# Hand-synchronised five-engine decoder block: sliding-window attention, causal cross-attention and 2:4-sparse FFN, with the next batch's projections interleaved

A Trainium2 kernel in raw Bass, reviewed for correctness before it was run.

## The reference

~~~python
import numpy as np
import jax
import jax.numpy as jnp
def _softmax(x, axis=-1):
    return jax.nn.softmax(x, axis=axis)
def _gelu(x):
    return jax.nn.gelu(x, approximate=True)
def _silu(x):
    return jax.nn.silu(x)
def _sigmoid(x):
    return jax.nn.sigmoid(x)
def _layernorm(x, axis=-1, eps=1e-05):
    m = jnp.mean(x, axis=axis, keepdims=True)
    v = jnp.var(x, axis=axis, keepdims=True)
    return (x - m) / jnp.sqrt(v + eps)
def _scatter_add(tgt, idx, src, axis=0):
    return tgt.at[idx].add(src)
def _segment_sum(src, seg, n):
    return jax.ops.segment_sum(src, seg, n)
kernel_name = 'mk_decoder_preln_d1_seqx_r8_1f55f2'
def setup_inputs(seed: int=0):
    np.random.seed(seed)
    _w = jnp.asarray
    def _rec_inputs():
        import jax
        import jax.numpy as jnp
        _rk = jax.random.key(seed)
        x = 7.22e-05 + 1 * jax.random.normal(jax.random.fold_in(_rk, 1), (4, 256, 256), jnp.float32)
        _lenS = 256 - jax.random.randint(jax.random.fold_in(_rk, 7), (4,), 0, max(1, 256 // 4) + 1, jnp.int32)
        _lenS2 = 1601 - jax.random.randint(jax.random.fold_in(_rk, 8), (4,), 0, max(1, 1601 // 4) + 1, jnp.int32)
        _ctx_512P = jax.random.normal(jax.random.fold_in(_rk, 11), (4, 16, 64), jnp.float32)
        _ctx_512c = jax.random.dirichlet(jax.random.fold_in(_rk, 511), 0.3 * jnp.ones((16,), jnp.float32), (4, 1601))
        _ctx_512t = jnp.einsum('bsk,bkd->bsd', _ctx_512c, _ctx_512P)
        _ctx_512t = _ctx_512t * jax.lax.rsqrt(jnp.mean(jnp.square(_ctx_512t)) + 1e-12) * 0.953939
        ctx_512 = -0.000514642 + 1.00011 * (_ctx_512t + 0.3 * jax.random.normal(jax.random.fold_in(_rk, 611), (4, 1601, 64), jnp.float32))
        return (x, ctx_512)
    x, ctx_512 = _rec_inputs()
    def _L0_attn_setup():
        import jax, jax.numpy as jnp
        import numpy as np
        H = 32
        KV = 8
        D = 64
        WIN = 64
        BASE = 10000.0
        def _rope_tables(S):
            inv_freq = 1.0 / BASE ** (jnp.arange(0, D, 2, dtype=jnp.float32) / D)
            t = jnp.arange(S, dtype=jnp.float32)
            freqs = t[:, None] * inv_freq[None, :]
            emb = jnp.concatenate([freqs, freqs], axis=-1)
            return (jnp.cos(emb)[:, None, :], jnp.sin(emb)[:, None, :])
        def _rotate_half(u):
            return jnp.concatenate([-u[..., D // 2:], u[..., :D // 2]], axis=-1)
        key = jax.random.key(seed)
        ks = jax.random.split(key, 5)
        B, S, DIM = (2, 256, 256)
        x = jax.random.normal(ks[0], (B, S, DIM), dtype=jnp.float32)
        wq = jax.random.normal(ks[1], (H * D, DIM), dtype=jnp.float32) * 0.02
        wk = jax.random.normal(ks[2], (KV * D, DIM), dtype=jnp.float32) * 0.02
        wv = jax.random.normal(ks[3], (KV * D, DIM), dtype=jnp.float32) * 0.02
        wo = jax.random.normal(ks[4], (DIM, H * D), dtype=jnp.float32) * 0.02
        return {'x': x, 'wq': wq, 'wk': wk, 'wv': wv, 'wo': wo}
    _L0_attn_all = _L0_attn_setup()
    _L0_attn_in = {k: v for k, v in _L0_attn_all.items() if k in ('wq', 'wk', 'wv', 'wo')}
    del _L0_attn_all
    def _L0_xattn_setup():
        import jax, jax.numpy as jnp
        import numpy as np
        B, S, H, NH, L = (2, 256, 256, 16, 64)
        HD = H // NH
        key = jax.random.key(seed)
        k1, k2, k3, k4, k5 = jax.random.split(key, 5)
        scale = 0.02
        return {'q': jax.random.normal(k1, (B, S, H), dtype=jnp.float32), 'latent_kv': jax.random.normal(k2, (B, S, L), dtype=jnp.float32), 'Wq': jax.random.normal(k3, (H, H), dtype=jnp.float32) * scale, 'Wkv_expand': jax.random.normal(k4, (2 * H, L), dtype=jnp.float32) * scale, 'Wout': jax.random.normal(k5, (H, H), dtype=jnp.float32) * scale}
    _L0_xattn_all = _L0_xattn_setup()
    _L0_xattn_in = {k: v for k, v in _L0_xattn_all.items() if k in ('Wq', 'Wkv_expand', 'Wout')}
    del _L0_xattn_all
    def _L0_ffn_setup():
        import jax, jax.numpy as jnp
        import numpy as np
        def _sparsify_2to4(h):
            B, S, I = h.shape
            g = h.reshape(B, S, I // 4, 4)
            a = jnp.abs(g)
            _, idx = jax.lax.top_k(a, 2)
            pos = jnp.arange(4)
            mask = (pos == idx[..., 0:1]) | (pos == idx[..., 1:2])
            return (g * mask.astype(g.dtype)).reshape(B, S, I)
        key = jax.random.key(seed)
        k1, k2, k3, k4 = jax.random.split(key, 4)
        B, S, H, I = (4, 256, 256, 1024)
        x = jax.random.normal(k1, (B, S, H), dtype=jnp.float32)
        w_gate = jax.random.normal(k2, (H, I), dtype=jnp.float32) / np.sqrt(H)
        w_up = jax.random.normal(k3, (H, I), dtype=jnp.float32) / np.sqrt(H)
        w_down = jax.random.normal(k4, (I, H), dtype=jnp.float32) / np.sqrt(I)
        return {'x': x, 'w_gate': w_gate, 'w_up': w_up, 'w_down': w_down}
    _L0_ffn_all = _L0_ffn_setup()
    _L0_ffn_in = {k: v for k, v in _L0_ffn_all.items() if k in ('w_gate', 'w_up', 'w_down')}
    del _L0_ffn_all
    return {'x': x, 'ctx_512': ctx_512, 'L0_attn_wq': _L0_attn_in['wq'], 'L0_attn_wk': _L0_attn_in['wk'], 'L0_attn_wv': _L0_attn_in['wv'], 'L0_attn_wo': _L0_attn_in['wo'], 'L0_xattn_Wq': _L0_xattn_in['Wq'], 'L0_xattn_Wkv_expand': _L0_xattn_in['Wkv_expand'], 'L0_xattn_Wout': _L0_xattn_in['Wout'], 'L0_ffn_w_gate': _L0_ffn_in['w_gate'], 'L0_ffn_w_up': _L0_ffn_in['w_up'], 'L0_ffn_w_down': _L0_ffn_in['w_down']}
def reference(x, ctx_512, L0_attn_wq, L0_attn_wk, L0_attn_wv, L0_attn_wo, L0_xattn_Wq, L0_xattn_Wkv_expand, L0_xattn_Wout, L0_ffn_w_gate, L0_ffn_w_up, L0_ffn_w_down):
    import jax
    import jax.numpy as jnp
    def _L0_attn_ref(x, wq, wk, wv, wo):
        import jax, jax.numpy as jnp
        import numpy as np
        H = 32
        KV = 8
        D = 64
        WIN = 64
        BASE = 10000.0
        def _rope_tables(S):
            inv_freq = 1.0 / BASE ** (jnp.arange(0, D, 2, dtype=jnp.float32) / D)
            t = jnp.arange(S, dtype=jnp.float32)
            freqs = t[:, None] * inv_freq[None, :]
            emb = jnp.concatenate([freqs, freqs], axis=-1)
            return (jnp.cos(emb)[:, None, :], jnp.sin(emb)[:, None, :])
        def _rotate_half(u):
            return jnp.concatenate([-u[..., D // 2:], u[..., :D // 2]], axis=-1)
        B, S, _ = x.shape
        q = (x @ wq.T).reshape(B, S, H, D)
        k = (x @ wk.T).reshape(B, S, KV, D)
        v = (x @ wv.T).reshape(B, S, KV, D)
        cos, sin = _rope_tables(S)
        q = q * cos + _rotate_half(q) * sin
        k = k * cos + _rotate_half(k) * sin
        q = q.transpose(0, 2, 1, 3)
        k = jnp.repeat(k.transpose(0, 2, 1, 3), H // KV, axis=1)
        v = jnp.repeat(v.transpose(0, 2, 1, 3), H // KV, axis=1)
        scale = 1.0 / jnp.sqrt(jnp.float32(D))
        scores = jnp.einsum('bhqd,bhkd->bhqk', q, k) * scale
        i = jnp.arange(S)[:, None]
        j = jnp.arange(S)[None, :]
        window_mask = jnp.abs(i - j) > WIN // 2
        causal_mask = j > i
        masked = window_mask | causal_mask
        scores = jnp.where(masked[None, None], -jnp.inf, scores)
        attn = jax.nn.softmax(scores, axis=-1)
        out = jnp.einsum('bhqk,bhkd->bhqd', attn, v)
        out = out.transpose(0, 2, 1, 3).reshape(B, S, H * D)
        return out @ wo.T
    def _L0_xattn_ref(q, latent_kv, Wq, Wkv_expand, Wout):
        import jax, jax.numpy as jnp
        import numpy as np
        B, S, H, NH, L = (2, 256, 256, 16, 64)
        HD = H // NH
        b, sq, _ = q.shape
        sk = latent_kv.shape[1]
        qp = q @ Wq.T
        kv = latent_kv @ Wkv_expand.T
        k, v = jnp.split(kv, 2, axis=-1)
        qh = qp.reshape(b, sq, NH, HD).transpose(0, 2, 1, 3)
        kh = k.reshape(b, sk, NH, HD).transpose(0, 2, 1, 3)
        vh = v.reshape(b, sk, NH, HD).transpose(0, 2, 1, 3)
        inv_sqrt_d = 1.0 / jnp.sqrt(jnp.float32(HD))
        scores = jnp.einsum('bhqd,bhkd->bhqk', qh, kh) * inv_sqrt_d
        causal = jnp.tril(jnp.ones((sq, sk), dtype=bool))
        scores = jnp.where(causal, scores, jnp.finfo(scores.dtype).min)
        attn = jax.nn.softmax(scores, axis=-1)
        out = jnp.einsum('bhqk,bhkd->bhqd', attn, vh)
        out = out.transpose(0, 2, 1, 3).reshape(b, sq, H)
        return out @ Wout.T
    def _L0_ffn_ref(x, w_gate, w_up, w_down):
        import jax, jax.numpy as jnp
        import numpy as np
        def _sparsify_2to4(h):
            B, S, I = h.shape
            g = h.reshape(B, S, I // 4, 4)
            a = jnp.abs(g)
            _, idx = jax.lax.top_k(a, 2)
            pos = jnp.arange(4)
            mask = (pos == idx[..., 0:1]) | (pos == idx[..., 1:2])
            return (g * mask.astype(g.dtype)).reshape(B, S, I)
        h = jax.nn.silu(jnp.einsum('bsh,hi->bsi', x, w_gate)) * jnp.einsum('bsh,hi->bsi', x, w_up)
        h_sparse = _sparsify_2to4(h)
        return jnp.einsum('bsi,ih->bsh', h_sparse, w_down)
    x = x + _L0_attn_ref(_layernorm(x, axis=-1), L0_attn_wq, L0_attn_wk, L0_attn_wv, L0_attn_wo)
    x = x + _L0_xattn_ref(_layernorm(x, axis=-1), ctx_512, L0_xattn_Wq, L0_xattn_Wkv_expand, L0_xattn_Wout)
    x = x + _L0_ffn_ref(_layernorm(x, axis=-1), L0_ffn_w_gate, L0_ffn_w_up, L0_ffn_w_down)
    return x
_drawn_inputs = setup_inputs
def setup_inputs(seed=0):
    import zlib
    import numpy as np
    out = dict(_drawn_inputs(seed))
    spreads = {}
    factors = {'L0_attn_wq': 4.545, 'L0_attn_wk': 4.394, 'L0_xattn_Wq': 41.962}
    for name, (base, spread) in spreads.items():
        noise = np.random.default_rng([zlib.crc32(name.encode()), seed]).standard_normal(out[name].shape)
        drawn = base * np.exp(spread * noise) if base else spread * noise
        out[name] = jnp.asarray(drawn.astype(out[name].dtype))
    for name, factor in factors.items():
        out[name] = (out[name] * factor).astype(out[name].dtype)
    return out
~~~

## The kernel

A first version; none has passed the check yet.

The kernel runs the whole pre-norm decoder layer for four batches with explicit semaphores. A three-bank PSUM ring carries every projection in a fixed order, while dedicated banks serve scores, transposed probabilities and attention outputs. Each batch's loop also normalises and projects the next batch's x, so that PE has work while softmax units are in flight. Window and cross attention use block-diagonal K and V, so each unit fills a whole bank. Additive masks enter PSUM through an identity matmul.

~~~python
from contextlib import ExitStack
import numpy as np
import concourse.bass as bass
from concourse import mybir
ALU = mybir.AluOpType
ACT = mybir.ActivationFunctionType
AX = mybir.AxisListType
F32 = mybir.dt.float32
BF16 = mybir.dt.bfloat16
P = 128
B, S, D = 4, 256, 256
KT = D // P
TT = S // P
H, KV, HD = 32, 8, 64
R = H // KV
HALF = HD // 2
WIN = 32
QB = 32
NQB = S // QB
WK = QB + WIN
PAIRS = KV // 2
GROUPS = KV // 4
QG = GROUPS * R
RG = QG + GROUPS
XH, XD, L = 16, 16, 64
HG = XH * XD // P
HPT = P // XD
XU0, XU1 = 4, 8
XU = XU0 + XU1
UNITS = NQB + XU
FF = 1024
FC = FF // (4 * P)
EPS = 1e-5
MASKED = -1.0e37
LAG_T, LAG_V = 2, 3
ND = 4
BANK_S, BANK_PT, BANK_O, BANK_M = 0, 2, 4, 5
NM = 3
FIRST_USES = ["ln1", "k0", "k1", "v0", "v1"] + [f"q{g}" for g in range(QG)]
USES = (["ln1", "k2", "v2", "wo", "k0", "k1", "v0", "ln2", "v1", "q2", "q0", "q1", "q2n",
         "out", "q3", "q4", "q5", "ln3", "q6", "q7"]
        + [f"{w}{c}{j}" for c in range(FC) for j in range(2) for w in ("gate", "up")]
        + ["down"])
QNAME = ["q0", "q1", "q2n", "q3", "q4", "q5", "q6", "q7"]
FIRST_USES = ["ln1", "k0", "k1", "v0", "v1"] + QNAME
LAST_USES = [u for u in USES if u not in FIRST_USES]
def ring_use(name, b):
    if b is None:
        n = FIRST_USES.index(name)
        return n % NM, n // NM
    last = isinstance(b, int) and b == B - 1
    n = (LAST_USES if last else USES).index(name)
    before = len([m for m in range(len(FIRST_USES)) if m % NM == n % NM])
    per = len([m for m in range(len(USES)) if m % NM == n % NM])
    return n % NM, b * per + (before + n // NM)
def pool_sums(n):
    batches, m = divmod(n, RG)
    return batches * (4 * GROUPS + 2 * QG) + (4 * m if m <= GROUPS else 4 * GROUPS + 2 * (m - GROUPS))
def build(nc, x, ctxT, wqk, wv, wo, xwq, xwk, xwv, xwo, wgu, wd, trig, masks, ident, rowmask, out):
    es = ExitStack()
    with es:
        def sb(name, shape, dt=F32):
            return es.enter_context(nc.sbuf_tensor(name, shape, dt))
        def sem(name):
            return es.enter_context(nc.semaphore(name))
        wqk_sb = sb("wqk_sb", [P, KT, RG, 2, P])
        wv_sb = sb("wv_sb", [P, KT, KV * HD])
        wo_sb = sb("wo_sb", [P, PAIRS, R, D])
        xwq_sb = sb("xwq_sb", [P, KT, D])
        xwk_sb = sb("xwk_sb", [L, D])
        xwv_sb = sb("xwv_sb", [L, D])
        xwo_sb = sb("xwo_sb", [P, HG, D])
        wgu_sb = sb("wgu_sb", [P, KT, 2, FC * 4, P])
        wd_sb = sb("wd_sb", [P, FC * 4, D])
        trig_sb = sb("trig_sb", [P, 3, S])
        mask_sb = sb("mask_sb", [P, 4, 512], BF16)
        ident_sb = sb("ident_sb", [P, P])
        ident_bf = sb("ident_bf", [P, P], BF16)
        rowmask_sb = sb("rowmask_sb", [P, HPT])
        power = sb("power", [P, TT])
        x_ln = sb("x_ln", [P, TT, D])
        x_res = sb("x_res", [P, TT, D])
        x1 = sb("x1", [P, TT, D])
        x2 = sb("x2", [P, TT, D])
        y = sb("y", [P, TT, D])
        stats = sb("stats", [P, 3, TT, 6])
        moments = sb("moments", [P, 3, TT, 2])
        vareps = sb("vareps", [P, 3, TT])
        rstd = sb("rstd", [P, 3, TT])
        xn = sb("xn", [P, 3, TT, D])
        xnT = sb("xnT", [P, 3, KT, S])
        rope = sb("rope", [P, 2, 2, 2, S])
        qs = sb("qs", [P, PAIRS, S, R])
        qs_rows = qs[:].rearrange("p c s r -> p c (s r)")
        kd = sb("kd", [P, PAIRS, 2, WIN + S])
        vb = sb("vb", [P, NQB, PAIRS, 2 * HD])
        prob = sb("prob", [P, ND, 512])
        mx = sb("mx", [P, ND, 8])
        total = sb("total", [P, ND, 8])
        inv = sb("inv", [P, ND, 8])
        pT = sb("pT", [P, 2, 512])
        ctx_sb = sb("ctx_sb", [L, S])
        k2T = sb("k2T", [P, HG, S])
        k2d = sb("k2d", [P, HG, HPT, S])
        v2z = sb("v2z", [P, TT, XH, 2 * XD])
        q2T = sb("q2T", [P, HG, S])
        o2T = sb("o2T", [P, HG, S])
        hidden = sb("hidden", [P, FC, 4, S])
        mask_f = hidden[:].rearrange("p c j s -> p (c j s)").rearrange("p (m n) -> p m n", m=4)
        mag = sb("mag", [P, 4, S])
        beats = sb("beats", [P, 6, S], BF16)
        part = sb("part", [P, 4, S], BF16)
        wins = sb("wins", [P, 4, S], BF16)
        ps = es.enter_context(nc.psum_tensor("ps", [P, 8, 512], F32))
        s_const = sem("s_const")
        s_wqk = sem("s_wqk")
        s_wv = sem("s_wv")
        s_wrest = [sem(f"s_w{n}") for n in ("wo", "xattn", "gu", "d")]
        s_wo, s_xw, s_wgu, s_wd = s_wrest
        s_xln = sem("s_xln")
        s_xres = sem("s_xres")
        s_ctx = sem("s_ctx")
        s_zero = sem("s_zero")
        s_cbf = sem("s_cbf")
        s_filled = [sem(f"s_filled{k}") for k in range(NM)]
        s_drained = [sem(f"s_drained{k}") for k in range(NM)]
        s_stats = sem("s_stats")
        s_mom = sem("s_mom")
        s_var = sem("s_var")
        s_rstd = sem("s_rstd")
        s_xn = sem("s_xn")
        s_addP = sem("s_addP")
        s_addV = sem("s_addV")
        s_score = sem("s_score")
        s_max = sem("s_max")
        s_sub = sem("s_sub")
        s_exp = sem("s_exp")
        s_sum = sem("s_sum")
        s_inv = sem("s_inv")
        s_norm = sem("s_norm")
        s_tr = sem("s_tr")
        s_pT = sem("s_pT")
        s_av = sem("s_av")
        s_oT = sem("s_oT")
        s_k2a = sem("s_k2a")
        s_k2p = sem("s_k2p")
        s_o2T = sem("s_o2T")
        s_mag = sem("s_mag")
        s_beats = sem("s_beats")
        s_part = sem("s_part")
        s_wins = sem("s_wins")
        s_kept = sem("s_kept")
        s_out = sem("s_out")
        def bank(name, b):
            k, _ = ring_use(name, b)
            return ps[:, BANK_M + k, :]
        def half_banks(name, b):
            return bank(name, b).rearrange("p (t n) -> p t n", t=2)
        def wait_filled(eng, name, b):
            k, n = ring_use(name, b)
            eng.wait_ge(s_filled[k], n + 1)
        def wait_drained(eng, name, b):
            k, n = ring_use(name, b)
            eng.wait_ge(s_drained[k], n + 1)
        def wait_before(eng, name, b):
            wait_drained(eng, name, b - 1 if not isinstance(b, int) or b else None)
        def filled(name, b):
            return s_filled[ring_use(name, b)[0]]
        def drained(name, b):
            return s_drained[ring_use(name, b)[0]]
        block = es.enter_context(nc.Block())
        @block.sync
        def _(sp):
            def load_x(b):
                return x[b].rearrange("(t p) d -> p t d", p=P)
            sp.dma_start(x_ln[:], load_x(0)).then_inc(s_xln, 16)
            sp.dma_start(ident_sb[:], ident).then_inc(s_const, 16)
            for g in (QG, QG + 1):
                sp.dma_start(wqk_sb[:, :, g], wqk[:, :, g]).then_inc(s_wqk, 16)
            sp.dma_start(trig_sb[:], trig).then_inc(s_const, 16)
            sp.dma_start(wv_sb[:], wv).then_inc(s_wv, 16)
            for g in range(0, QG, 4):
                sp.dma_start(wqk_sb[:, :, g:g + 4], wqk[:, :, g:g + 4]).then_inc(s_wqk, 16)
            sp.dma_start(mask_f, masks).then_inc(s_const, 16)
            sp.dma_start(rowmask_sb[:], rowmask).then_inc(s_const, 16)
            sp.dma_start(x_res[:], load_x(0)).then_inc(s_xres, 16)
            sp.dma_start(ctx_sb[:], ctxT[0]).then_inc(s_ctx, 16)
            sp.dma_start(xwk_sb[:], xwk).then_inc(s_xw, 16)
            sp.dma_start(xwv_sb[:], xwv).then_inc(s_xw, 16)
            sp.dma_start(wo_sb[:], wo).then_inc(s_wo, 16)
            sp.dma_start(xwq_sb[:], xwq).then_inc(s_xw, 16)
            sp.dma_start(xwo_sb[:], xwo).then_inc(s_xw, 16)
            sp.dma_start(wgu_sb[:], wgu).then_inc(s_wgu, 16)
            sp.dma_start(wd_sb[:], wd).then_inc(s_wd, 16)
            for b in range(B):
                if b + 1 < B:
                    sp.wait_ge(s_xn, 3 * b - 1 if b else 1)
                    sp.dma_start(x_ln[:], load_x(b + 1)).then_inc(s_xln, 16)
                    wait_drained(sp, "wo", b)
                    sp.dma_start(x_res[:], load_x(b + 1)).then_inc(s_xres, 16)
                    wait_filled(sp, "v2", b)
                    sp.dma_start(ctx_sb[:], ctxT[b + 1]).then_inc(s_ctx, 16)
                wait_drained(sp, "down", b)
                sp.dma_start(out[b].rearrange("(t p) d -> p t d", p=P), y[:]).then_inc(s_out, 16)
            sp.wait_ge(s_out, 16 * B)
        @block.tensor
        def _(pe):
            def claim(name, b):
                k, n = ring_use(name, b)
                if not (isinstance(n, int) and n == 0):
                    pe.wait_ge(s_drained[k], n)
            def transpose_norm(name, b, which, n):
                claim(name, b)
                pe.wait_ge(s_xn, n)
                o = half_banks(name, b)
                for k in range(KT):
                    for t in range(TT):
                        mm = pe.transpose(o[:, k, t * P:(t + 1) * P], xn[:, which, t, k * P:(k + 1) * P],
                                          ident_sb[:])
                mm.then_inc(filled(name, b), 1)
            def rope_group(name, b, g):
                claim(name, b)
                o = half_banks(name, b)
                for half in range(2):
                    for k in range(KT):
                        mm = pe.matmul(o[:, half, :], wqk_sb[:, k, g, half, :], xnT[:, 0, k, :],
                                       start=(k == 0), stop=(k == KT - 1))
                mm.then_inc(filled(name, b), 1)
            def v_tile(name, b, t):
                claim(name, b)
                for k in range(KT):
                    mm = pe.matmul(bank(name, b), xnT[:, 0, k, t * P:(t + 1) * P], wv_sb[:, k, :],
                                   start=(k == 0), stop=(k == KT - 1))
                mm.then_inc(filled(name, b), 1)
            def unit_scores(b, i):
                u = UNITS * b + i
                if not (isinstance(b, int) and u < 2):
                    pe.wait_ge(s_sub, u - 1)
                o = ps[:, BANK_S + i % 2, :]
                if i < NQB:
                    if i == 0:
                        pe.wait_ge(s_addP, pool_sums(RG) * (b + 1))
                        pe.wait_ge(s_addV, RG * (b + 1))
                    pe.matmul(o, ident_bf[:], mask_sb[:, 0 if i == 0 else 1, :], start=True, stop=False,
                              skip_group_check=True)
                    for p in range(PAIRS):
                        mm = pe.matmul(o[:, p * P:(p + 1) * P], qs_rows[:, p, i * P:(i + 1) * P],
                                       kd[:, p, :, i * QB:i * QB + WK], start=False, stop=(p == PAIRS - 1),
                                       skip_group_check=True)
                else:
                    j = i - NQB
                    if j == 0:
                        wait_drained(pe, "q2", b)
                        pe.wait_ge(s_k2a, b + 1)
                    if j == XU0 // HG:
                        pe.wait_ge(s_k2p, b + 1)
                    tile = 0 if j < XU0 else 1
                    n = 4 if tile == 0 else 2
                    h0 = j * 4 if tile == 0 else (j - XU0) * 2
                    pe.matmul(o, ident_bf[:], mask_sb[:, 2 + tile, :], start=True, stop=False,
                              skip_group_check=True)
                    mm = pe.matmul(o, q2T[:, h0 // HPT, tile * P:(tile + 1) * P],
                                   k2d[:, h0 // HPT, h0 % HPT:h0 % HPT + n, 0:(tile + 1) * P],
                                   start=False, stop=True, skip_group_check=True)
                mm.then_inc(s_score, 1)
            def unit_transpose(b, i):
                u = UNITS * b + i
                pe.wait_ge(s_norm, u + 1)
                if not (isinstance(b, int) and u < 2):
                    pe.wait_ge(s_pT, u - 1)
                for c in range(4):
                    mm = pe.transpose(ps[:, BANK_PT + i % 2, c * P:(c + 1) * P],
                                      prob[:, i % ND, c * P:(c + 1) * P], ident_sb[:])
                mm.then_inc(s_tr, 1)
            def unit_values(b, i):
                u = UNITS * b + i
                pe.wait_ge(s_pT, u + 1)
                pT_i = pT[:, i % 2, :].rearrange("p (c n) -> p c n", c=4)
                if i < NQB:
                    if i == 0:
                        wait_before(pe, "v0", b)
                        wait_before(pe, "v1", b)
                        if not (isinstance(b, int) and b == 0):
                            pe.wait_ge(s_o2T, b)
                    else:
                        pe.wait_ge(s_oT, NQB * b + i)
                    for p in range(PAIRS):
                        mm = pe.matmul(ps[:, BANK_O, p * P:(p + 1) * P], vb[:, i, p, :], pT_i[:, p, :],
                                       start=True, stop=True)
                else:
                    j = i - NQB
                    if j == 0:
                        wait_drained(pe, "v2", b)
                        pe.wait_ge(s_oT, NQB * (b + 1))
                    tile = 0 if j < XU0 else 1
                    h0 = j * 4 if tile == 0 else (j - XU0) * 2
                    for pair in range(2 - tile):
                        quad = (h0 + 2 * pair) % HPT // 2
                        o = ps[32 * quad:32 * quad + 32, BANK_O, :].rearrange("p (g s) -> p g s", g=HG)
                        n = 0
                        for h in range(2):
                            for kt in range(tile + 1):
                                c = (2 * pair + h) if tile == 0 else 2 * h + kt
                                mm = pe.matmul(o[:, h0 // HPT, tile * P:(tile + 1) * P],
                                               v2z[:, kt, h0 + 2 * pair + h, :], pT_i[:, c, :],
                                               start=(n == 0), stop=(n == 2 * (tile + 1) - 1))
                                n += 1
                mm.then_inc(s_av, 1)
            def window_out(b, t):
                if t == 0:
                    claim("wo", b)
                pe.wait_ge(s_oT, NQB * b + NQB // TT * (t + 1))
                n = 0
                for p in range(PAIRS):
                    for r in range(R):
                        mm = pe.matmul(half_banks("wo", b)[:, t, :], qs[:, p, t * P:(t + 1) * P, r],
                                       wo_sb[:, p, r, :], start=(n == 0), stop=(n == H // 2 - 1))
                        n += 1
                if t == TT - 1:
                    mm.then_inc(filled("wo", b), 1)
            def latent_kv(b):
                pe.wait_ge(s_ctx, 16 * (b + 1))
                claim("k2", b)
                for g in range(HG):
                    mm = pe.matmul(half_banks("k2", b)[:, g, :], xwk_sb[:, g * P:(g + 1) * P], ctx_sb[:],
                                   start=True, stop=True)
                mm.then_inc(filled("k2", b), 1)
                claim("v2", b)
                for t in range(TT):
                    mm = pe.matmul(half_banks("v2", b)[:, t, :], ctx_sb[:, t * P:(t + 1) * P], xwv_sb[:],
                                   start=True, stop=True)
                mm.then_inc(filled("v2", b), 1)
            def cross_q(b):
                claim("q2", b)
                wait_drained(pe, "ln2", b)
                for g in range(HG):
                    for k in range(KT):
                        mm = pe.matmul(half_banks("q2", b)[:, g, :], xwq_sb[:, k, g * P:(g + 1) * P],
                                       xnT[:, 1, k, :], start=(k == 0), stop=(k == KT - 1))
                mm.then_inc(filled("q2", b), 1)
            def cross_out(b):
                claim("out", b)
                pe.wait_ge(s_o2T, b + 1)
                for t in range(TT):
                    for g in range(HG):
                        mm = pe.matmul(half_banks("out", b)[:, t, :], o2T[:, g, t * P:(t + 1) * P],
                                       xwo_sb[:, g, :], start=(g == 0), stop=(g == HG - 1))
                mm.then_inc(filled("out", b), 1)
            def gate_up(b, c, j):
                for w, name in enumerate(("gate", "up")):
                    use = f"{name}{c}{j}"
                    claim(use, b)
                    for m in range(2):
                        for k in range(KT):
                            mm = pe.matmul(half_banks(use, b)[:, m, :], wgu_sb[:, k, w, c * 4 + 2 * j + m, :],
                                           xnT[:, 2, k, :], start=(k == 0), stop=(k == KT - 1))
                    mm.then_inc(filled(use, b), 1)
            def down(b, c):
                if c == 0:
                    claim("down", b)
                pe.wait_ge(s_kept, FC * b + c + 1)
                for t in range(TT):
                    for j in range(4):
                        mm = pe.matmul(half_banks("down", b)[:, t, :], hidden[:, c, j, t * P:(t + 1) * P],
                                       wd_sb[:, c * 4 + j, :], start=(c == 0 and t == 0 and j == 0),
                                       stop=(c == FC - 1 and j == 3), skip_group_check=True)
                if c == FC - 1:
                    mm.then_inc(filled("down", b), 1)
            def batch(b, more):
                for i in range(NQB + LAG_V):
                    if i < NQB:
                        unit_scores(b, i)
                    if i == 3 and more:
                        transpose_norm("ln1", b, 0, 3 * (b + 1) + 1 - 2)
                    if i == NQB:
                        latent_kv(b)
                    if LAG_T <= i < NQB + LAG_T:
                        unit_transpose(b, i - LAG_T)
                    if i == NQB + 2:
                        window_out(b, 0)
                    if i >= LAG_V:
                        unit_values(b, i - LAG_V)
                window_out(b, 1)
                if more:
                    wait_drained(pe, "ln1", b)
                    rope_group("k0", b, QG)
                    rope_group("k1", b, QG + 1)
                    v_tile("v0", b, 0)
                transpose_norm("ln2", b, 1, 3 * b + (3 if more else 2))
                if more:
                    v_tile("v1", b, 1)
                cross_q(b)
                for i in range(XU + LAG_V):
                    if i < XU:
                        unit_scores(b, NQB + i)
                    if i >= XU and more:
                        rope_group(QNAME[i - XU], b, i - XU)
                    if LAG_T <= i < XU + LAG_T:
                        unit_transpose(b, NQB + i - LAG_T)
                    if i >= LAG_V:
                        unit_values(b, NQB + i - LAG_V)
                cross_out(b)
                if more:
                    for g in range(3, 6):
                        rope_group(QNAME[g], b, g)
                transpose_norm("ln3", b, 2, 3 * b + (4 if more else 3))
                if more:
                    for g in range(6, QG):
                        rope_group(QNAME[g], b, g)
                wait_drained(pe, "ln3", b)
                for c in range(FC):
                    for j in range(2):
                        gate_up(b, c, j)
                for c in range(FC):
                    down(b, c)
            pe.wait_ge(s_const, 16 * 4)
            transpose_norm("ln1", None, 0, 1)
            wait_drained(pe, "ln1", None)
            pe.wait_ge(s_wqk, 16 * (GROUPS + 2))
            rope_group("k0", None, QG)
            rope_group("k1", None, QG + 1)
            pe.wait_ge(s_wv, 16)
            v_tile("v0", None, 0)
            v_tile("v1", None, 1)
            for g in range(QG):
                rope_group(QNAME[g], None, g)
            pe.wait_ge(s_cbf, 2)
            pe.wait_ge(s_zero, 3)
            pe.wait_ge(s_wo, 16)
            pe.wait_ge(s_xw, 16 * 4)
            pe.wait_ge(s_wgu, 16)
            pe.wait_ge(s_wd, 16)
            for b in range(B):
                batch(b, b + 1 < B)
        @block.vector
        def _(dve):
            def layer_norm(src, which, n):
                for t in range(TT):
                    ins = dve.bn_stats(stats[:, which, t, :], src[:, t, :])
                ins.then_inc(s_stats, 1)
                dve.wait_ge(s_stats, n)
                for t in range(TT):
                    ins = dve.bn_aggr(moments[:, which, t, :], stats[:, which, t, :])
                ins.then_inc(s_mom, 1)
                dve.wait_ge(s_mom, n)
                dve.tensor_scalar(vareps[:, which, :], moments[:, which, :, 1], EPS, None,
                                  ALU.add).then_inc(s_var, 1)
                dve.wait_ge(s_rstd, n)
                for t in range(TT):
                    ins = dve.tensor_scalar(xn[:, which, t, :], src[:, t, :], moments[:, which, t, 0:1],
                                            rstd[:, which, t:t + 1], ALU.subtract, ALU.mult)
                ins.then_inc(s_xn, 1)
            def rope_group(name, b, g, n):
                wait_filled(dve, name, b)
                if n > 2:
                    dve.wait_ge(s_addP, pool_sums(n - 2))
                src = half_banks(name, b)
                ring = (n - 1) % 2
                cos, sin = rope[:, ring, 0], rope[:, ring, 1]
                dve.tensor_tensor(cos, src, trig_sb[:, 0:1, :].broadcast_to([P, 2, S]), ALU.mult)
                dve.tensor_tensor(sin, src, trig_sb[:, 1:3, :], ALU.mult)\
                   .then_inc(drained(name, b), 1)
            def rope_sums(name, b, g, n):
                wait_drained(dve, name, b)
                ring = (n - 1) % 2
                cos, sin = rope[:, ring, 0], rope[:, ring, 1]
                if g < QG:
                    G, r = g // R, g % R
                    for up in range(2):
                        rows = slice(64 * up, 64 * up + 64)
                        ins = dve.tensor_tensor(qs[64:128, 2 * G + up, :, r], cos[rows, 1, :], sin[rows, 0, :],
                                                ALU.add)
                else:
                    G = g - QG
                    for i in range(4):
                        rows = slice(32 * i, 32 * i + 32)
                        to = 64 + 32 * (i % 2)
                        ins = dve.tensor_tensor(kd[to:to + 32, 2 * G + i // 2, i % 2, WIN:], cos[rows, 1, :],
                                                sin[rows, 0, :], ALU.add)
                ins.then_inc(s_addV, 1)
            def unit_shape(i):
                return dict(g=8 if i < NQB else (4 if i - NQB < XU0 else 2))
            def unit_max(b, i):
                u = UNITS * b + i
                g = unit_shape(i)["g"]
                src = ps[:, BANK_S + i % 2, :].rearrange("p (g k) -> p g k", g=g)
                dve.wait_ge(s_score, u + 1)
                dve.tensor_reduce(mx[:, i % ND, 0:g], src, AX.X, ALU.max).then_inc(s_max, 1)
                dve.wait_ge(s_max, u + 1)
                if not (isinstance(b, int) and u < ND):
                    dve.wait_ge(s_tr, u - ND + 1)
                dve.tensor_tensor(prob[:, i % ND, :].rearrange("p (g k) -> p g k", g=g), src,
                                  mx[:, i % ND, 0:g].unsqueeze(2).broadcast_to([P, g, 512 // g]),
                                  ALU.subtract).then_inc(s_sub, 1)
            def unit_sum(b, i):
                u = UNITS * b + i
                g = unit_shape(i)["g"]
                dve.wait_ge(s_exp, u + 1)
                dve.tensor_reduce(total[:, i % ND, 0:g], prob[:, i % ND, :].rearrange("p (g k) -> p g k", g=g),
                                  AX.X, ALU.add).then_inc(s_sum, 1)
                dve.wait_ge(s_sum, u + 1)
                if not (isinstance(b, int) and u < ND):
                    dve.wait_ge(s_norm, u - ND + 1)
                dve.reciprocal(inv[:, i % ND, 0:g], total[:, i % ND, 0:g]).then_inc(s_inv, 1)
            def chunk_values(b, c, j):
                wait_filled(dve, f"up{c}{j}", b)
                wait_drained(dve, f"gate{c}{j}", b)
                h = hidden[:, c, 2 * j:2 * j + 2, :]
                dve.tensor_tensor(h, h, half_banks(f"up{c}{j}", b), ALU.mult)\
                   .then_inc(drained(f"up{c}{j}", b), 1)
            def sparsify(b, c):
                n = FC * b + c + 1
                dve.wait_ge(s_mag, n)
                dve.tensor_tensor(beats[:, 0:2, :], mag[:, 0::2, :], mag[:, 1::2, :], ALU.is_ge)
                dve.tensor_tensor(beats[:, 2:4, :], mag[:, 0:2, :], mag[:, 2:4, :], ALU.is_ge)
                dve.tensor_tensor(beats[:, 4, :], mag[:, 0, :], mag[:, 3, :], ALU.is_ge)
                dve.tensor_tensor(beats[:, 5, :], mag[:, 1, :], mag[:, 2, :], ALU.is_ge).then_inc(s_beats, 1)
                dve.wait_ge(s_beats, n)
                b01, b23, b02, b13, b03, b12 = (beats[:, k, :] for k in range(6))
                dve.tensor_tensor(part[:, 0:2, :], beats[:, 2:4, :], beats[:, 4:6, :], ALU.add)
                dve.tensor_tensor(part[:, 2, :], b02, b12, ALU.add)
                dve.tensor_tensor(part[:, 3, :], b13, b03, ALU.add).then_inc(s_part, 1)
                dve.wait_ge(s_part, n)
                dve.tensor_tensor(wins[:, 0, :], part[:, 0, :], b01, ALU.add)
                dve.tensor_tensor(wins[:, 1, :], part[:, 1, :], b01, ALU.subtract)
                dve.tensor_tensor(wins[:, 2, :], b23, part[:, 2, :], ALU.subtract)
                dve.tensor_tensor(wins[:, 3, :], part[:, 3, :], b23, ALU.add).then_inc(s_wins, 1)
                dve.wait_ge(s_wins, n)
                for j, (op, least) in enumerate(((ALU.is_ge, 2.0), (ALU.is_ge, 1.0), (ALU.is_ge, 0.0),
                                                 (ALU.is_le, 1.0))):
                    ins = dve.scalar_tensor_tensor(hidden[:, c, j, :], wins[:, j, :], least, hidden[:, c, j, :],
                                                   op, ALU.mult)
                ins.then_inc(s_kept, 1)
            def add_out(b):
                wait_filled(dve, "down", b)
                if not (isinstance(b, int) and b == 0):
                    dve.wait_ge(s_out, 16 * b)
                dve.tensor_tensor(y[:], half_banks("down", b), x2[:], ALU.add)\
                   .then_inc(drained("down", b), 1)
            def batch(b, more):
                for i in range(NQB + 1):
                    if i < NQB:
                        unit_max(b, i)
                    if i >= 1:
                        unit_sum(b, i - 1)
                    if i == 1 and more:
                        dve.wait_ge(s_xln, 16 * (b + 2))
                        layer_norm(x_ln, 0, 3 * b + 2)
                wait_filled(dve, "wo", b)
                dve.wait_ge(s_xres, 16 * (b + 1))
                dve.tensor_tensor(x1[:], half_banks("wo", b), x_res[:], ALU.add)\
                   .then_inc(drained("wo", b), 1)
                wait_drained(dve, "wo", b)
                layer_norm(x1, 1, 3 * b + (3 if more else 2))
                n = RG * (b + 1)
                if more:
                    for g in range(GROUPS):
                        rope_group(f"k{g}", b, QG + g, n + g + 1)
                        rope_sums(f"k{g}", b, QG + g, n + g + 1)
                for i in range(XU + 1):
                    if i < XU:
                        unit_max(b, NQB + i)
                    if i >= 1:
                        unit_sum(b, NQB + i - 1)
                if more:
                    for g in range(3):
                        rope_group(QNAME[g], b, g, n + GROUPS + g + 1)
                        rope_sums(QNAME[g], b, g, n + GROUPS + g + 1)
                wait_filled(dve, "out", b)
                dve.tensor_tensor(x2[:], half_banks("out", b), x1[:], ALU.add)\
                   .then_inc(drained("out", b), 1)
                wait_drained(dve, "out", b)
                layer_norm(x2, 2, 3 * b + (4 if more else 3))
                if more:
                    for g in range(3, QG):
                        rope_group(QNAME[g], b, g, n + GROUPS + g + 1)
                        rope_sums(QNAME[g], b, g, n + GROUPS + g + 1)
                for c in range(FC):
                    for j in range(2):
                        chunk_values(b, c, j)
                    sparsify(b, c)
                add_out(b)
            dve.memset(power[:], -0.5).then_inc(s_zero, 1)
            dve.wait_ge(s_xln, 16)
            layer_norm(x_ln, 0, 1)
            dve.memset(v2z[:], 0.0).then_inc(s_zero, 1)
            dve.wait_ge(s_const, 16 * 4)
            dve.tensor_copy(ident_bf[:], ident_sb[:]).then_inc(s_cbf, 1)
            dve.wait_ge(s_zero, 3)
            for g in range(GROUPS):
                rope_group(f"k{g}", None, QG + g, g + 1)
                rope_sums(f"k{g}", None, QG + g, g + 1)
            dve.tensor_copy(mask_sb[:], mask_f).then_inc(s_cbf, 1)
            for g in range(QG):
                rope_group(QNAME[g], None, g, GROUPS + g + 1)
                rope_sums(QNAME[g], None, g, GROUPS + g + 1)
            for b in range(B):
                batch(b, b + 1 < B)
        @block.gpsimd
        def _(pool):
            def inverse_root(which, n):
                pool.wait_ge(s_var, n)
                pool.tensor_tensor(rstd[:, which, :], vareps[:, which, :], power[:], ALU.pow).then_inc(s_rstd, 1)
            def rope_sums(name, b, g, n):
                wait_drained(pool, name, b)
                ring = (n - 1) % 2
                cos, sin = rope[:, ring, 0], rope[:, ring, 1]
                done = pool_sums(n - 1)
                if g < QG:
                    G, r = g // R, g % R
                    for up in range(2):
                        if done + up:
                            pool.wait_ge(s_addP, done + up)
                        rows = slice(64 * up, 64 * up + 64)
                        pool.tensor_tensor(qs[0:64, 2 * G + up, :, r], cos[rows, 0, :], sin[rows, 1, :],
                                           ALU.add).then_inc(s_addP, 1)
                else:
                    G = g - QG
                    for i in range(4):
                        if done + i:
                            pool.wait_ge(s_addP, done + i)
                        rows = slice(32 * i, 32 * i + 32)
                        to = 32 * (i % 2)
                        pool.tensor_tensor(kd[to:to + 32, 2 * G + i // 2, i % 2, WIN:], cos[rows, 0, :],
                                           sin[rows, 1, :], ALU.add).then_inc(s_addP, 1)
            def unit_norm(b, i):
                u = UNITS * b + i
                g = 8 if i < NQB else (4 if i - NQB < XU0 else 2)
                pool.wait_ge(s_inv, u + 1)
                p = prob[:, i % ND, :].rearrange("p (g k) -> p g k", g=g)
                pool.tensor_tensor(p, p, inv[:, i % ND, 0:g].unsqueeze(2).broadcast_to([P, g, 512 // g]),
                                   ALU.mult).then_inc(s_norm, 1)
            def batch(b, more):
                pool.wait_ge(s_addP, pool_sums(RG) * (b + 1))
                for i in range(NQB):
                    if i == 1 and more:
                        inverse_root(0, 3 * b + 2)
                    unit_norm(b, i)
                inverse_root(1, 3 * b + (3 if more else 2))
                wait_drained(pool, "k2", b)
                for h in range(HPT):
                    ins = pool.tensor_scalar(k2d[:, 1, h, :], k2T[:, 1, :], rowmask_sb[:, h:h + 1], None, ALU.mult)
                ins.then_inc(s_k2p, 1)
                n = RG * (b + 1)
                if more:
                    pool.wait_ge(s_k2p, b + 1)
                    for g in range(GROUPS):
                        rope_sums(f"k{g}", b, QG + g, n + g + 1)
                    pool.wait_ge(s_addP, pool_sums(RG) * (b + 1) + pool_sums(GROUPS))
                for i in range(XU):
                    unit_norm(b, NQB + i)
                if more:
                    pool.wait_ge(s_norm, UNITS * (b + 1))
                    for g in range(3):
                        rope_sums(QNAME[g], b, g, n + GROUPS + g + 1)
                    pool.wait_ge(s_addP, pool_sums(RG) * (b + 1) + pool_sums(GROUPS + 3))
                inverse_root(2, 3 * b + (4 if more else 3))
                if more:
                    pool.wait_ge(s_rstd, 3 * b + 4)
                    for g in range(3, QG):
                        rope_sums(QNAME[g], b, g, n + GROUPS + g + 1)
            pool.wait_ge(s_zero, 1)
            inverse_root(0, 1)
            pool.memset(kd[:], 0.0)
            pool.memset(vb[:], 0.0).then_inc(s_zero, 1)
            pool.wait_ge(s_zero, 3)
            pool.wait_ge(s_const, 16 * 4)
            for g in range(GROUPS):
                rope_sums(f"k{g}", None, QG + g, g + 1)
            for g in range(QG):
                rope_sums(QNAME[g], None, g, GROUPS + g + 1)
            for b in range(B):
                batch(b, b + 1 < B)
        @block.scalar
        def _(act):
            def copy_norm(name, b, which):
                wait_filled(act, name, b)
                act.activation(xnT[:, which], half_banks(name, b), ACT.Copy)\
                   .then_inc(drained(name, b), 1)
            def v_blocks(name, b, t):
                wait_filled(act, name, b)
                src = bank(name, b).rearrange("p (c e d) -> p c e d", c=PAIRS, e=2)
                for q in range(P // QB):
                    u = P // QB * t + q
                    for e in range(2):
                        for own in range(2):
                            if u + 1 - own >= NQB:
                                continue
                            to = 64 * e + WIN * own
                            ins = act.activation(vb[to:to + QB, u + 1 - own, :, e * HD:(e + 1) * HD],
                                                 src[q * QB:(q + 1) * QB, :, e, :], ACT.Copy)
                ins.then_inc(drained(name, b), 1)
            def unit_exp(b, i):
                u = UNITS * b + i
                act.wait_ge(s_sub, u + 1)
                p = prob[:, i % ND, :]
                act.activation(p, p, ACT.Exp, scale=float((HD if i < NQB else XD) ** -0.5)).then_inc(s_exp, 1)
            def unit_pT(b, i):
                u = UNITS * b + i
                act.wait_ge(s_tr, u + 1)
                if not (isinstance(b, int) and u < 2):
                    act.wait_ge(s_av, u - 1)
                act.activation(pT[:, i % 2, :], ps[:, BANK_PT + i % 2, :], ACT.Copy).then_inc(s_pT, 1)
            def unit_out(b, i):
                act.wait_ge(s_av, UNITS * b + i + 1)
                act.activation(qs_rows[:, :, i * P:(i + 1) * P],
                               ps[:, BANK_O, :].rearrange("p (c n) -> p c n", c=PAIRS), ACT.Copy).then_inc(s_oT, 1)
            def latent_kv(b):
                wait_filled(act, "k2", b)
                act.activation(k2T[:], half_banks("k2", b), ACT.Copy)\
                   .then_inc(drained("k2", b), 1)
                wait_filled(act, "v2", b)
                src = half_banks("v2", b).rearrange("p t (h e d) -> p t h e d", h=XH // 2, e=2)
                for e in range(2):
                    for t in range(TT):
                        ins = act.activation(v2z[:, t, e::2, e * XD:(e + 1) * XD], src[:, t, :, e, :], ACT.Copy)
                ins.then_inc(drained("v2", b), 1)
            def batch(b, more):
                for i in range(NQB + LAG_V):
                    if i < NQB:
                        unit_exp(b, i)
                    if i == 3 and more:
                        copy_norm("ln1", b, 0)
                    if LAG_T <= i < NQB + LAG_T:
                        unit_pT(b, i - LAG_T)
                    if i >= LAG_V:
                        unit_out(b, i - LAG_V)
                    if i == NQB:
                        latent_kv(b)
                wait_drained(act, "k2", b)
                for h in range(HPT):
                    ins = act.activation(k2d[:, 0, h, :], k2T[:, 0, :], ACT.Copy, scale=rowmask_sb[:, h:h + 1])
                ins.then_inc(s_k2a, 1)
                if more:
                    v_blocks("v0", b, 0)
                copy_norm("ln2", b, 1)
                if more:
                    v_blocks("v1", b, 1)
                wait_filled(act, "q2", b)
                act.activation(q2T[:], half_banks("q2", b), ACT.Copy)\
                   .then_inc(drained("q2", b), 1)
                for i in range(XU + LAG_T):
                    if i < XU:
                        unit_exp(b, NQB + i)
                    if i >= LAG_T:
                        unit_pT(b, NQB + i - LAG_T)
                act.wait_ge(s_av, UNITS * (b + 1))
                act.activation(o2T[:], ps[:, BANK_O, :].rearrange("p (g s) -> p g s", g=HG), ACT.Copy)\
                   .then_inc(s_o2T, 1)
                copy_norm("ln3", b, 2)
                for c in range(FC):
                    for j in range(2):
                        use = f"gate{c}{j}"
                        wait_filled(act, use, b)
                        if not (isinstance(b, int) and b == 0):
                            wait_filled(act, "down", b - 1)
                        act.activation(hidden[:, c, 2 * j:2 * j + 2, :], half_banks(use, b), ACT.Silu)\
                   .then_inc(drained(use, b), 1)
                    wait_drained(act, f"up{c}1", b)
                    if c or not (isinstance(b, int) and b == 0):
                        act.wait_ge(s_beats, FC * b + c)
                    act.activation(mag[:], hidden[:, c], ACT.Abs).then_inc(s_mag, 1)
            act.wait_ge(s_const, 16 * 4)
            copy_norm("ln1", None, 0)
            act.wait_ge(s_zero, 3)
            v_blocks("v0", None, 0)
            v_blocks("v1", None, 1)
            for b in range(B):
                batch(b, b + 1 < B)
def constants():
    inv_freq = (1.0 / np.float32(10000.0) ** (np.arange(0, HD, 2, dtype=np.float32) / np.float32(HD)))
    angle = np.arange(S, dtype=np.float32)[:, None] * inv_freq.astype(np.float32)[None, :]
    cos, sin = np.cos(angle).T, np.sin(angle).T
    trig = np.tile(np.stack([cos, sin, -sin], axis=1), (4, 1, 1)).astype(np.float32)
    q, k = np.arange(QB)[:, None], np.arange(WK)[None, :]
    hidden = (k > WIN + q) | (k < q)
    first = hidden | (k < WIN)
    masks = np.zeros((P, 4, 512), np.float32)
    masks[:, 0] = np.tile(np.repeat(np.where(first, MASKED, 0.0), R, 0), (1, KV))
    masks[:, 1] = np.tile(np.repeat(np.where(hidden, MASKED, 0.0), R, 0), (1, KV))
    later = np.where(np.arange(P)[None, :] > np.arange(P)[:, None], MASKED, 0.0)
    masks[:, 2] = np.tile(later, (1, 4))
    masks[:, 3] = np.tile(np.concatenate([np.zeros((P, P)), later], 1), (1, 2))
    rowmask = (np.arange(P)[:, None] // XD == np.arange(HPT)[None, :]).astype(np.float32)
    return trig, masks, np.eye(P, dtype=np.float32), rowmask
def kernel(x, ctx_512, L0_attn_wq, L0_attn_wk, L0_attn_wv, L0_attn_wo, L0_xattn_Wq, L0_xattn_Wkv_expand,
           L0_xattn_Wout, L0_ffn_w_gate, L0_ffn_w_up, L0_ffn_w_down):
    import concourse.bacc as bacc
    from concourse.bass_utils import run_bass_kernel_spmd
    a = np.asarray
    q = a(L0_attn_wq).reshape(GROUPS, 4, R, 2, HALF, D).transpose(5, 0, 2, 3, 1, 4).reshape(D, QG, 2, P)
    k = a(L0_attn_wk).reshape(GROUPS, 4, 2, HALF, D).transpose(4, 0, 2, 1, 3).reshape(D, GROUPS, 2, P)
    by_k = lambda w: w.reshape(KT, P, *w.shape[1:]).swapaxes(0, 1)
    ffn = lambda w: by_k(a(w).reshape(D, FC, P, 4).transpose(0, 1, 3, 2).reshape(D, FC * 4, P))
    trig, masks, ident, rowmask = constants()
    arrays = {
        "x": a(x),
        "ctxT": a(ctx_512)[:, :S].transpose(0, 2, 1),
        "wqk": by_k(np.concatenate([q, k], axis=1)),
        "wv": by_k(a(L0_attn_wv).T),
        "wo": a(L0_attn_wo).T.reshape(PAIRS, 2, R, HD, D).transpose(1, 3, 0, 2, 4).reshape(P, PAIRS, R, D),
        "xwq": by_k(a(L0_xattn_Wq).T),
        "xwk": a(L0_xattn_Wkv_expand)[:D].T,
        "xwv": a(L0_xattn_Wkv_expand)[D:].T,
        "xwo": by_k(a(L0_xattn_Wout).T),
        "wgu": np.stack([ffn(L0_ffn_w_gate), ffn(L0_ffn_w_up)], axis=2),
        "wd": a(L0_ffn_w_down).reshape(FC, P, 4, D).transpose(1, 0, 2, 3).reshape(P, FC * 4, D),
        "trig": trig, "masks": masks, "ident": ident, "rowmask": rowmask,
    }
    nc = bacc.Bacc("TRN2", target_bir_lowering=False, num_devices=1)
    args, feeds = {}, {}
    for name, v in arrays.items():
        feeds[f"in_{name}"] = np.ascontiguousarray(v)
        args[name] = nc.dram_tensor(f"in_{name}", v.shape, F32, kind="ExternalInput").ap()
    args["out"] = nc.dram_tensor("out_0", (B, S, D), F32, kind="ExternalOutput").ap()
    build(nc, **args)
    r = run_bass_kernel_spmd(nc, [feeds], core_ids=[0])
    return r.results[0]["out_0"]
~~~

## The check

The check is the build for the chip, then a run in the instruction-level simulator with its race detector on. The run must end, and the outputs must be finite and agree with the reference within bounds. The ways it can end:

A. it passes
B. a data race: two accesses to the same memory (SBUF, PSUM or DRAM) that nothing orders, a PSUM bank conflict among them
C. a semaphore race: a wait that different increments can meet, or an increment or clear that is not ordered with a wait and can change what the wait sees
D. deadlock or hang: instructions wait on each other for ever, whether the build finds the cycle, the simulator stops, or the run times out
E. NaN or inf turns up in an output or on the way
F. wrong values: finite, but they differ from the reference by more than the check allows
G. a read of memory that was never written or still holds another tile's data, or an access out of bounds
H. the build refuses the kernel: no space, an operand or instruction that the hardware rules do not allow, or a check of the builder such as low-precision accumulation
I. the chip stops the program with an error

## The review, before the run

**PSUM ring.** `USES` has 29 entries, giving 10, 10 and 9 per bank. `FIRST_USES` has 13, giving 5, 4 and 4. For b=3, `ring_use` takes `b * per` from `USES` and its position from `LAST_USES`; k2 therefore gets 3·10+5 = 35 in bank 0, exactly the number of prior uses. PE issues in list order: ln1, k2, v2, wo, k0, k1, v0, ln2, v1, q2, q0, q1, q2n, out, and so on. The name `q2n` keeps rope group 2 apart from cross `q2`. ACT and DVE both increment `s_drained[k]`, but `claim` waits for the previous drain before the next fill, so those increments are totally ordered.

**Deadlock.** The tight chains were followed.
- ln2 (index 7, bank 1) needs k0 drained. DVE drains k0 after its LN2, and LN2 does not need PE's ln2.
- ln3 (bank 2) needs q3 drained. DVE reaches q3 after LN3, and PE filled q3 before ln3.
- `out` (bank 1) needs q0 drained, which DVE does before waiting on `out`.
- DVE's LN at i==1 waits on Pool, which first needs `unit_norm(0)`. `unit_sum(0)` precedes the LN on DVE.
- SP issues x_ln(b+1) before it waits on wo(b).

**Counts.**
- `s_xn` is 1, then 3b+2, 3b+3, 3b+4, and 11, 12 in the last batch. Every PE, Pool and SP wait matches.
- `pool_sums(RG)` is 24 per batch and `s_addV` is 10.
- `s_wqk` receives four DMAs, and `16 * (GROUPS + 2)` is 64.
- `s_const` and `s_xw` are waited on only at their full 64.
- `s_zero >= 1` can only be met by the `power` memset, because the v2z memset follows `s_rstd` and Pool's increment comes later.

**Reused buffers.**
- `prob` (4 slots): DVE waits `s_tr >= u-3`. `inv`: DVE waits `s_norm >= u-3`.
- `pT` and the score and transpose banks (2 slots): the waits are `u-1`. UNITS=20 divides by both 2 and 4, so slots continue across batches.
- `rope` (2 slots): DVE waits `pool_sums(n - 2)`.
- `BANK_O`: PE waits `s_oT` per window unit, `s_oT >= 8(b+1)` before cross units, and `s_o2T` before the next batch.
- `qs` is overwritten by `unit_out`, then by the next rope only after `q0` fills, which follows `wo` on PE.
- `k2T`: Pool's read is covered by PE's `s_k2p` wait before the next k2 fill.
- `hidden` is first the mask staging area. PE's `s_cbf >= 2` precedes any gate fill. Later `wait_filled(act, "down", b - 1)` protects it.

**Same-engine RAW.** `s_stats`, `s_mom`, `s_max`, `s_sum`, `s_beats`, `s_part`, `s_wins` and the drained waits cover it. Pool's partition-shifting sums have waits between them.

**Written bits.** Scores start with a full-bank mask matmul. `down` starts once, so t=1 finds clear bits and overwrites. Cross values complete each 32-partition group before another start in that quadrant. All 128×512 elements are written before `o2T` is read.

**Uninitialised data.** `kd`, `vb` and `v2z` are zeroed. The key prefix and off-diagonal blocks stay zero.

**Layouts and numerics.** Rope signs agree: `cos[0]+sin[1]` gives x1·cos − x2·sin. The window is q ≤ k ≤ 32+q. The last 1345 context keys are causally hidden. Wins thresholds 2, 1, 0 and ≤1 reproduce top-2 with ties to the lower index. −1e37 stays finite through the subtraction, and every row has an unmasked key.

**Hardware rules.** Each DVE tensor_tensor has at most one PSUM input. Pool never touches PSUM. Both inputs of each rope sum start in the same partition.

**Least trusted place.** SBUF space: the tensors sum to 212,376 bytes per partition, against 224 KiB − 16 KiB = 212,992 (the Trainium skill's SBUF page). With 32-byte rounding the total is about 212,448. It fits with roughly 540 bytes left, if the builder's own constants stay small. After that come Pool's `ALU.pow` and near-tie flips in the sparsifier.

Chances: A 66, B 7, C 3, D 4, E 2, F 6, G 2, H 9, I 1.

Forecast: A

## The result

The version passed the check.

## Why

The run ended with no race, no refusal and values within bounds. No earlier try and no run with a part left out is shown, so every slip below is reasoned from the code and not run.

**PSUM ring.** `claim` waits on `pe.wait_ge(s_drained[k], n)`, where `n` comes from `ring_use`.
- `FIRST_USES` puts 5, 4 and 4 uses on the three banks. `USES` puts 10, 10 and 9 on them.
- PE issues the uses of each batch in list order, so the count always means "the previous tenant is out".
- In the last batch k2 has count 3·10+5 = 35, which is the number of earlier uses of bank 0.
- The separate name `q2n` matters. Had rope group 2 been called `q2`, `USES.index` would have found only the first of the two entries, at 9 and 12. Both fall on bank 0, so the second use would have had a count one too low. `LAST_USES` would also have dropped the cross `q2`, because it leaves out every name in `FIRST_USES`.

**Open accumulation.** `down` leaves a partial sum in its bank across two `c` trips, with both `t` halves in one bank. It uses `start=(c == 0 and t == 0 and j == 0)`. The Trainium skill's PSUM page says that a first matmul clears the written bits of the whole bank in the quadrants it writes. The `t` = 1 half therefore finds clear bits and overwrites, and the `c` = 1 matmuls add. With `start=(c == 0 and j == 0)`, the second start would clear the bits of `t` = 0, and its `c` = 0 sum would be lost with no error.

**The two-slot `rope` ring.** DVE writes a slot, and both DVE and Pool read it. The wait `dve.wait_ge(s_addP, pool_sums(n - 2))` covers Pool's reads of group n−2, and `wait_drained(dve, name, b)` in `rope_sums` of group n−1 covers DVE's own. At n = 11 the count is 22, which is 8 for the two k groups plus 14 for seven q groups. In the groups before the first batch, waiting for one group fewer would let DVE overwrite a slot that Pool may still be reading.

**`prob`, `pT` and the unit banks.** `dve.wait_ge(s_tr, u - ND + 1)` waits until unit u−4 has been transposed out of its slot. The two-slot buffers wait for unit u−2 through `s_sub`, `s_pT` and `s_av`. Slots are picked by `i % ND` and `i % 2`, while the waits use `u = UNITS * b + i`. The two agree across batches only because 20 is a multiple of both 4 and 2.

**`BANK_O`.** It has two kinds of tenant. Window units wait for `s_oT`, the first cross unit waits for `s_oT` at 8(b+1), and the first window unit of the next batch waits for `s_o2T`. The last wait repeats one that PE has already met: `cross_out` of the batch before waits for the same `s_o2T` count.

**`qs`.** It holds queries, then attention outputs, then the next queries. `unit_out(i)` overwrites only the 128 columns that unit i has already scored. The next queries wait for the fill of `q0`, which PE issues after `wo`.

**Selection.** The subtractions in `wins` replace complements, so the thresholds 2, 1, 0 and at most 1 all mean "at least two wins". `is_ge` from the lower index gives ties to that index, as `top_k` does.

**Space.** The tensors come to 212,376 bytes per partition before padding, and the build accepted them. The builder's true limit is not shown.

A pass does not show which waits are redundant, nor how far the values lie from the bounds.

## On a chip

The Trainium skill's ScalarE page measures `exp` on trn2 at up to 165 ULP and calls the activation results not fp32-exact; whether the simulator gives the same values for `Exp` and `Silu` is not shown. A small difference in `Silu` could change which two of four near-equal magnitudes survive. Pool's `ALU.pow` on a chip is likewise open, since nothing shown covers it.

## The review in hindsight

The forecast was right. The step that decided it was counting ring uses per bank, including the last batch's 35, and then following ln2, ln3 and `out` back to the drains they need. That closed the likeliest deadlock and the likeliest race with numbers.

The deadlock trace is incomplete in one respect: those three chains hold for batches that still have a next batch. In the last batch the uses fall on other banks. There ln2 needs k2 drained, q2 needs v2, `out` needs `wo`, and ln3 needs ln2. Each of these drains needs only PE work issued before the claim that waits for it, so the conclusion stands, but the review worked out only the count for that batch.

It also left out the reuse of `xn` and `xnT`. DVE rewrites `xn[:, 0]` only after an earlier `k0` fill, which follows the `ln1` transposes on PE. ACT rewrites `xnT[:, 0]` only after the new `ln1` fill, which follows the old projections on PE.

Its least trusted place, SBUF space, was added up correctly and fitted.

## What to carry to other kernels

When a PSUM ring is driven by a list of use names, check that the names are unique, that the issue order equals the list order, and that the counts carry into a shortened last trip. When slots are picked by a per-trip index but waits use a global one, check that the trip length is a multiple of every slot count. When several partial sums are open at once in a bank on trn2, check that sums sharing a 32-partition quadrant use disjoint columns, and that the start flag is carried only by the first matmul issued in each 32-partition quadrant of that bank, because a start clears the written bits of the whole bank in the quadrants it writes and in no others.
